# A change to a kernel

A Trainium2 kernel in raw Bass. Each change is traced through the code before it is run; then its result is given, and at the end why.

## The inputs

From the reference program:

~~~python
kernel_name = 'mk_seq_postln_d1_jaxref_r4_444ed0'
_drawn_inputs = setup_inputs
def setup_inputs(seed: int=0):
    np.random.seed(seed)
    _w = jnp.asarray
    def _L0_attn_setup():
        import jax, jax.numpy as jnp
        import numpy as np
        STAGES = 3
        CAUSAL = True
        def sine_positional_encoding(T, D, dtype=jnp.float32):
            pos = jnp.arange(T, dtype=dtype)[:, None]
            i = jnp.arange(D)[None, :]
            angle = pos / jnp.power(jnp.asarray(10000.0, dtype), (2 * (i // 2)).astype(dtype) / D)
            return jnp.where(i % 2 == 0, jnp.sin(angle), jnp.cos(angle))
        key = jax.random.key(seed)
        kX, kWp, kbp, kWf, kbf = jax.random.split(key, 5)
        B, T, D = (4, 1024, 256)
        X = jax.random.normal(kX, (B, T, D), dtype=jnp.float32)
        Wp = jax.random.normal(kWp, (D, (STAGES + 1) * D), dtype=jnp.float32) / np.sqrt(D)
        bp = jnp.zeros(((STAGES + 1) * D,), dtype=jnp.float32)
        Wf = jax.random.normal(kWf, (D, STAGES * D), dtype=jnp.float32) / np.sqrt(D)
        bf = jnp.zeros((STAGES * D,), dtype=jnp.float32)
        return {'X': X, 'Wp': Wp, 'bp': bp, 'Wf': Wf, 'bf': bf}
    _L0_attn_in = _L0_attn_setup()
    def _L0_ffn_setup():
        import jax, jax.numpy as jnp
        import numpy as np
        DIM = 256
        HIDDEN = 768
        SCALE = 1.0 / 127.0
        def _dequant(w_int, dtype):
            return w_int.astype(dtype) * jnp.asarray(SCALE, dtype)
        key = jax.random.key(seed)
        k_x, k_g, k_u, k_d = jax.random.split(key, 4)
        x = jax.random.normal(k_x, (4, 512, DIM), dtype=jnp.float32)
        w_gate = jax.random.randint(k_g, (HIDDEN, DIM), -127, 128, dtype=jnp.int32)
        w_up = jax.random.randint(k_u, (HIDDEN, DIM), -127, 128, dtype=jnp.int32)
        w_down = jax.random.randint(k_d, (DIM, HIDDEN), -127, 128, dtype=jnp.int32)
        return {'x': x, 'w_gate': w_gate, 'w_up': w_up, 'w_down': w_down}
    _L0_ffn_in = _L0_ffn_setup()
    _d = {'L0_attn_X': _L0_attn_in['X'], 'L0_attn_Wp': _L0_attn_in['Wp'], 'L0_attn_bp': _L0_attn_in['bp'], 'L0_attn_Wf': _L0_attn_in['Wf'], 'L0_attn_bf': _L0_attn_in['bf'], 'L0_ffn_w_gate': _L0_ffn_in['w_gate'], 'L0_ffn_w_up': _L0_ffn_in['w_up'], 'L0_ffn_w_down': _L0_ffn_in['w_down']}
    _x0 = _d['L0_attn_X']
    _d['L0_attn_X'] = jax.random.normal(jax.random.fold_in(jax.random.key(seed), 1), (4, 2048, 256), dtype=_x0.dtype)
    del _x0
    return _d
def setup_inputs(seed=0):
    import zlib
    import numpy as np
    out = dict(_drawn_inputs(seed))
    spreads = {'L0_attn_bp': (0.0, 0.1), 'L0_attn_bf': (0.0, 0.1)}
    factors = {}
    for name, (base, spread) in spreads.items():
        noise = np.random.default_rng([zlib.crc32(name.encode()), seed]).standard_normal(out[name].shape)
        drawn = base * np.exp(spread * noise) if base else spread * noise
        out[name] = jnp.asarray(drawn.astype(out[name].dtype))
    for name, factor in factors.items():
        out[name] = (out[name] * factor).astype(out[name].dtype)
    return out
~~~

## The kernel

This version passes the check below. Parts that the changes do not touch are left out, as marked.

~~~python
from contextlib import ExitStack
import numpy as np
import concourse.bass as bass
from concourse import mybir
F32 = mybir.dt.float32
F16 = mybir.dt.float16
I32 = mybir.dt.int32
F32R = mybir.dt.float32r
ALU = mybir.AluOpType
ACT = mybir.ActivationFunctionType
P = 128
NB, T, D = 4, 2048, 256
NS = 3
# ... lines 14 to 19 stand in the diff
QW = CQ * NB
NSUB, CS = 4, 16
TSLOT = 3
XTS = 3
XSS = 4
PBK = 4
KT = D // P
NL = 2 * P
HID = 768
HM = HID // P
# ... lines 30 to 40 stand in the diff
        def sb(name, shape, dt=F32, scope=ctx):
            return scope.enter_context(nc.sbuf_tensor(name, shape, dt))
        def sem(name):
            return ctx.enter_context(nc.semaphore(name))
        def turned(i):
            return i % 2
        def taps(m):
            return slice(0, P) if turned(m // 2) else slice(P - 1, NL - 1)
# ... lines 49 to 55 stand in the diff
        scl = sb("scl", [P, 3], I32)
        iscl = sb("iscl", [P, 3], I32)
# ... lines 58 to 65 left out
        with ExitStack() as ffn:
            sg = sb("sg", [P, 3, NTOK], F32, ffn)
            hf = sb("hf", [P, 3, NTOK], F32, ffn)
            hh = sb("hh", [P, 2, HM, NTOK], F16, ffn)
# ... lines 70 to 81 stand in the diff
            xr = sb("xr", [P, 2, NB, D], F32, ffn)
            wq = sb("wq", [P, 3, 2 * HID], F16, ffn)
            xh = sb("xh", [P, 2, KT, NTOK], F16, ffn)
            xl = sb("xl", [P, 2, KT, NTOK], F16, ffn)
            x1 = sb("x1", [P, 2, NB, D], F32, ffn)
            x1n = sb("x1n", [P, 3, NB, D], F32, ffn)
        xs = sb("xs", [P, XSS, 2, KT, P], F32R)
# ... lines 89 to 94 stand in the diff
        yh1 = sb("yh1", [P, NA, W], F16)
        yl1 = sb("yl1", [P, NA, W], F16)
# ... lines 97 to 105 stand in the diff
        wu = wq[:, 1].rearrange("p (k h) -> p k h", k=KT)
# ... lines 107 to 126 stand in the diff
        f_hi = sem("f_hi")
        f_rows = sem("f_rows")
        f_stored = sem("f_stored")
        wfx_ready = sem("wfx_ready")
        xt_in = [sem(f"xt_in{k}") for k in range(XTS)]
# ... lines 132 to 136 left out
        proj_used = sem("proj_used")
# ... lines 138 to 143 left out
        norm_sum = sem("norm_sum")
# ... lines 145 to 147 left out
        yh_ready = sem("yh_ready")
# ... lines 149 to 163 stand in the diff
        id_in = sem("id_in")
        w_in = [sem(f"w_in{k}") for k in range(2)]
        w_cast = sem("w_cast")
        xr_in = [sem(f"xr_in{k}") for k in range(2)]
        x1_ready = sem("x1_ready")
# ... lines 169 to 189 left out
        xview = X.rearrange("b (a t) d -> t a b d", t=P)
# ... lines 191 to 202 stand in the diff
            return 16 * (m // 2 + 1)
        def add_x(eng, k):
            eng.tensor_tensor(x1[:, k % 2].rearrange("p b (g c) -> p b g c", g=NG),
                              y[:, :, k, :].rearrange("p g (c b) -> p b g c", b=NB),
                              xr[:, k % 2].rearrange("p b (g c) -> p b g c", g=NG), ALU.add).then_inc(x1_ready, 1)
# ... lines 208 to 211 left out
        with nc.Block() as block:
# ... lines 213 to 219 stand in the diff
                    src = bass.AP(tensor=fscr_ap.tensor, offset=(i * D + g * CG + j * CS) * (2 * NL),
                                  ap=[[2, P], [2 * NL, CS], [1, 2 * P]])
                    sp.dma_start(toep[:, slot(s)], src).then_inc(toep_in[slot(s)], 16)
                def load_piece(q):
                    src = bass.AP(tensor=fscr_ap.tensor, offset=q * CQ * (2 * NL), ap=[[2, P], [2 * NL, CQ], [1, 2 * P]])
                    sp.dma_start(toep[:, 0, q % 2 * CQ:(q % 2 + 1) * CQ], src).then_inc(piece_in[q % 2], 16)
# ... lines 226 to 235 stand in the diff
                for m in range(2 * NA):
                    p, a = m // NA, m % NA
                    if m + XTS < 2 * NA:
                        sp.wait_ge(x_lo, NB * (m + 1))
# ... lines 240 to 268 left out
                sp.wait_ge(g_out[1], NA // 2 * 48)
# ... lines 270 to 275 stand in the diff
                            sp.wait_ge(toep_done, 2 * s + 2)
                            load_filter(s + TSLOT)
                        if u < NU - 1:
                            if u < NU - NG:
                                sp.wait_ge(sq_done, NG * NSEG + u * NSEG + 2 * j + 2)
# ... lines 281 to 299 stand in the diff
                for k in range(3):
                    sp.wait_ge(x1_ready, k + 1)
# ... lines 302 to 310 left out
            def _(pe):
                def project(n):
# ... lines 313 to 316 left out
                    for k in range(KT):
                        if n == 0:
                            pe.wait_ge(wp_lo, k + 1)
                        for q, (hx, hw) in enumerate(((0, 0), (0, 1), (1, 0))):
                            mm = pe.matmul(b_proj[n % PBK][:, :], xs[:, n % XSS, hx, k, :],
                                           wps[:, hw, k, p * 512:(p + 1) * 512],
                                           start=(k == 0 and q == 0), stop=(k == KT - 1 and q == 2))
                    mm.then_inc(proj_done, 1)
                def state(u, k):
                    n = u * NE + k
                    e0 = k if turned(u // NG) else NA - 1 - k
# ... lines 328 to 339 stand in the diff
                    s = u * NSUB + q // 2
                    if part == 0:
                        if m < NQ + 2:
                            pe.wait_ge(piece_in[q % 2], (m // 2 + 1) * 16)
# ... lines 344 to 388 stand in the diff
                    if k >= 1:
                        pe.wait_ge(xl_ready, k * KT)
                    for t in range(KT):
                        for b in range(NB):
                            mm = pe.transpose(b_t[t][:, b * P:(b + 1) * P], x1n[:, k % 3, b, t * P:(t + 1) * P], ident[:])
# ... lines 394 to 402 left out
                def gate_part(k, m):
                    if m >= 2 or k >= 1:
                        pe.wait_ge(sg_ready, k * HM + m - 1)
                    ffn_up(k, m, wg, b_g[m % 2]).then_inc(g_done, 1)
# ... lines 407 to 422 left out
                for n in range(NT):
                    project(n)
                    if n == 5:
                        pe.wait_ge(s_wf, 48)
                        for m in range(6):
                            for h in range(2):
# ... lines 429 to 452 stand in the diff
                            state(u, k)
                        if k == 0 and 1 <= u < NU:
                            toeplitz(u, NQ - 1, 1)
                        if u + 1 < NU:
                            if k % 2:
# ... lines 458 to 486 stand in the diff
                for k in range(NA):
# ... lines 488 to 500 left out
            def _(act):
                def split(n):
                    m, b = n // NB, n % NB
                    if b == 0:
# ... lines 505 to 511 stand in the diff
                def first_squares(s):
                    act.wait_ge(proj_used, NB * (2 * s + 2))
                    for g in range(NG):
                        if NG * s + g:
# ... lines 516 to 527 stand in the diff
                        if u >= 2:
                            act.wait_ge(st_done, (u - 1) * NE)
                    if u * NQ + q >= 1:
                        act.wait_ge(yl_ready, u * NQ + q)
                    cols = slice(q * QW, (q + 1) * QW)
                    nc.scalar.activation(b_y[:, :].rearrange("p (a w) -> p a w", w=QW), y[:, u % NG, :, cols], ACT.Copy,
                                         scale=scale(u)).then_inc(ys_ready, 1)
                    nc.scalar.activation(yh[u % 2][:, :, cols], y[:, u % NG, :, cols], ACT.Copy,
                                         scale=scale(u)).then_inc(yh_ready, 1)
                def evacuate(u, q):
                    m = u * NQ + q
# ... lines 539 to 545 stand in the diff
                    nc.scalar.activation(gate[:, 2 * s:2 * s + 2], y[:, u % NG, 2 * s:2 * s + 2], ACT.Square,
                                         accum_out=nrm[:, u % NG, s:s + 1]).then_inc(sq_done, 1)
                def cast(e):
                    act.wait_ge(w_in[e % 2], (e // 2 + 1) * 16)
                    nc.scalar.activation(wq[:, e // 2, e % 2 * HID:(e % 2 + 1) * HID], wi[:, e % 2], ACT.Copy).then_inc(
# ... lines 551 to 578 left out
                for n in range(NT):
                    split(n)
                    if n == 0:
# ... lines 582 to 584 left out
                        act.dma_start(wp[:, :, 512:1024], WP[:, :, 512:1024]).then_inc(wp_in, 16)
                    if n == 6:
# ... lines 587 to 610 stand in the diff
                        h = (n - 42) // 8
# ... lines 612 to 618 stand in the diff
                    if n == 2:
                        first_squares(NSEG - 1)
# ... lines 621 to 625 left out
                high(1, 0)
# ... lines 627 to 637 stand in the diff
                            high(u + 2, 0)
# ... lines 639 to 644 left out
                        if k in (0, 2, 4) and 0 <= u - 1 < NU - NG:
                            square(u - 1, 5 + k // 2)
# ... lines 647 to 657 stand in the diff
                    silu(k, 1)
# ... lines 659 to 675 left out
            def _(dve):
# ... lines 677 to 680 left out
                def collect(n):
# ... lines 682 to 687 left out
                    if p == 0:
# ... lines 689 to 692 left out
                        nc.vector.tensor_tensor(
                            st[:, s, 0].rearrange("p g (c b) -> p (g c) b", b=NB)[:, :, b],
                            src[:, D:2 * D], bp[:, D:2 * D], ALU.add).then_inc(proj_used, 1)
                    else:
                        nc.vector.tensor_tensor(
                            st[:, s].rearrange("p s g (c b) -> p (s g c) b", b=NB)[:, :, b],
# ... lines 699 to 705 stand in the diff
                                            ALU.logical_shift_right).then_inc(ebits_ready, 1)
                    dve.wait_ge(ebits_ready, u + 1)
                    k = u % 3
                    nc.vector.tensor_scalar(scl[:, k:k + 1], ebits[:], -float(1 << 23), float(199 << 23),
                                            ALU.mult, ALU.add)
                    nc.vector.tensor_scalar(iscl[:, k:k + 1], ebits[:], float(1 << 23), float(55 << 23),
# ... lines 712 to 725 stand in the diff
                        dve.wait_ge(toep_out, NQ * (u + 1))
                    dve.wait_ge(r_done, n + 1)
# ... lines 728 to 730 left out
                def low(u, q):
# ... lines 732 to 787 left out
                for n in range(NT):
# ... lines 789 to 791 left out
                    if n == 5:
                        dve.wait_ge(s_wf, 48)
                        for m in range(6):
                            dve.wait_ge(f_done, m // 3 * 3 + 3)
                            nc.vector.tensor_scalar(ftmp[:, m * P:(m + 1) * P], bank[m // 3][:, m % 3 * P:(m % 3 + 1) * P],
                                                    bfc[:, m:m + 1], None, ALU.add).then_inc(f_tmp, 1)
                    if n == 7:
                        for m in range(6):
# ... lines 800 to 805 stand in the diff
                    if n == 5:
                        factors(0)
                    if n == 8:
                        factors(1)
# ... lines 810 to 817 stand in the diff
                            factors(u + 2)
                        if k <= 1 and u >= 1:
# ... lines 820 to 852 stand in the diff
                    product(k, 1)
# ... lines 854 to 865 left out
                sum2(NA - 1)
# ... lines 867 to 879 stand in the diff
                    else:
                        pool.wait_ge(z_done, u * NE + a)
# ... lines 882 to 885 left out
                def add(k):
                    pool.wait_ge(xr_in[k % 2], (k // 2 + 1) * 16)
                    add_x(nc.gpsimd, k)
                def root(slot, count):
                    pool.wait_ge(mean_ready, count)
                    nc.gpsimd.tensor_tensor(rs[:, slot], mv[:, slot, :, 1], epst[:], ALU.add).then_inc(var_ready, 1)
                    nc.gpsimd.tensor_tensor(nb[:, slot], mv[:, slot, :, 0], minus[:], ALU.mult).then_inc(neg_ready, 1)
                    pool.wait_ge(var_ready, count)
                    nc.gpsimd.tensor_tensor(rs[:, slot], rs[:, slot], mhalf[:], ALU.pow).then_inc(root_ready, 1)
                    pool.wait_ge(root_ready, count)
                    pool.wait_ge(neg_ready, count)
                    nc.gpsimd.tensor_tensor(nb[:, slot], nb[:, slot], rs[:, slot], ALU.mult).then_inc(rstd, 1)
                def low_h(k, m):
# ... lines 899 to 924 stand in the diff
                    low_h(k, 0)
# ... lines 926 to 940 left out
def tables():
    k = np.arange(P)
# ... lines 943 to 968 stand in the diff
    arrays = {
        "XT": X.reshape(NB, NA, P, KT, P).transpose(4, 3, 1, 0, 2),
        "X": X,
        "WP": np.asarray(L0_attn_Wp)[:, cols].reshape(KT, P, (NS + 1) * D).transpose(1, 0, 2),
        "BP": np.asarray(L0_attn_bp)[cols],
# ... lines 974 to 980 stand in the diff
        "WDT": np.asarray(L0_ffn_w_down).T.reshape(HM, P, D).transpose(1, 0, 2),
# ... lines 982 to 991 left out
~~~

## The check

Each version is built for the chip and then run in the instruction-level simulator with its race detector on. The run must end, and the outputs must be finite and agree with the reference within bounds. A version can fail by a data race, a semaphore race, a deadlock, NaN or inf, wrong values, a read of memory that it has not written, or a refusal by the build. The simulator fills memory that was never written with NaN and refuses most reads of bytes that still belong to an earlier tile.

## Change 1, to the kernel above

~~~diff
--- before.py
+++ after.py
@@ -14,6 +14,8 @@
 NA = T // P
 NG, CG = 4, 64
 W = NB * CG
+KEEP = 47
+NF = P // 2
 NU = NS * NG
 NE = NA - 1
 NQ, CQ = 8, 8
@@ -30,11 +32,10 @@
 NTOK = NB * P
 NSEG = 8
 EPS = 1e-5
-BSC = 2.0 ** -3
 XS = 2.0 ** 10
 HS = 2.0 ** -2
 QS = 1.0 / 127.0
-def program(nc, XT, X, WP, BP, WF, BFC, BFR, POSR, EF, EI, STEP, SEL, ONES, IDENT, WGT, WUT, WDT, OUT):
+def program(nc, XT, X, WP, BP, WF, BFC, BFR, POSR, CM, CB, EF, EI, ONES, IDENT, WGT, WUT, WDT, OUT):
     fscr_ap = nc.dram_tensor("filter_rows", [NS * D, NL * 2], F16).ap()
     gate_ap = nc.dram_tensor("gates", [NS, NA, P, NG * W], F32).ap()
     with ExitStack() as ctx:
@@ -49,7 +50,6 @@
         bank = [ctx.enter_context(nc.psum_tensor(f"bank{i}", [P, 512], F32)) for i in range(8)]
         y = sb("y", [P, NG, NA, W])
         ones = sb("ones", [P, P])
-        pb = sb("pb", [P, 2, W], F16)
         nrm = sb("nrm", [P, NG, NSEG])
         total = sb("total", [P, 1])
         ebits = sb("ebits", [P, 1], I32)
@@ -70,12 +70,12 @@
             hl = sb("hl", [P, 2, HM, NTOK], F16, ffn)
             zz = sb("zz", [P, NB, D], F32, ffn)
             oo = sb("oo", [P, 2, NB, D], F32, ffn)
-        ef = sb("ef", [P, NA, 4, P], F16)
+        ef = sb("ef", [P, NA, 2, P], F16)
         ei = sb("ei", [P, 2, T])
-        step = sb("step", [P, NE, P], F16)
-        sel = sb("sel", [P, NA, P], F16)
-        wfx = sb("wfx", [P, NU, 2, 2, CG])
-        bfr = sb("bfr", [P // 2, NS * D])
+        wfx = sb("wfx", [P, NU, 2, CG])
+        bfr = sb("bfr", [P, NS * D])
+        prod = sb("prod", [P, 3, 2, W])
+        xt = sb("xt", [P, XTS, KT, NB, P])
         with ExitStack() as ffn:
             ident = sb("ident", [P, P], F32, ffn)
             wi = sb("wi", [P, 2, HID], I32, ffn)
@@ -89,6 +89,10 @@
         bp = sb("bp", [P, (NS + 1) * D])
         posr = sb("posr", [P, 2, 2, P])
         bfc = sb("bfc", [P, NS * D // P])
+        cb = sb("cb", [P, 4])
+        cm = sb("cm", [P, 2, 2, P])
+        wf = sb("wf", [P, 2, NS * D])
+        spare = sb("spare", [P, 512])
         yh0 = sb("yh0", [P, NA, W], F16)
         yl0 = sb("yl0", [P, NA, W], F16)
         toep = sb("toep", [P, TSLOT, CS, 2 * P], F16)
@@ -97,9 +101,6 @@
         with nc.sbuf_tensor("wps", [P, 2, KT, (NS + 1) * D], F32R) as wps:
             pass
         gate = sb("gate", [P, NA, W])
-        prod = sb("prod", [P, 2, 2, 2, W])
-        gz = sb("gz", [P, 3, 2, W])
-        pv = sb("pv", [P // 2, W])
         yh, yl = (yh0, yh1), (yl0, yl1)
         junk = yl1[:, 0:NA // NSEG]
         wg = wq[:, 0].rearrange("p (k h) -> p k h", k=KT)
@@ -107,20 +108,18 @@
         wd = wq[:, 2].rearrange("p (k h) -> p k h", k=HM)
         wp = toep[:, 0].rearrange("p c l -> p (c l)").bitcast(F32).rearrange("p (k e) -> p k e", k=KT)
         st = toep[:, 1:3].rearrange("p u c l -> p (u c l)").bitcast(F32).rearrange("p (n s g w) -> p n s g w", n=2, s=2, g=NG)
-        xt = [v.rearrange("p (k b t) -> p k b t", k=KT, b=NB) for v in (
-            prod[:, 0].rearrange("p r j w -> p (r j w)"), prod[:, 1].rearrange("p r j w -> p (r j w)"),
-            gz[:, 0:2].rearrange("p n j w -> p (n j w)"))]
-        wf = yh0[:].rearrange("p a w -> p (a w)").bitcast(F32)[:, 0:2 * NS * D].rearrange("p (h e) -> p h e", h=2)
         frow = yl0[:].rearrange("p a w -> p (a w)")[:, 0:NS * D // P * NL * 2].rearrange("p (m l h) -> p m l h", h=2, l=NL)
         ftmp = yh1[:].rearrange("p a w -> p (a w)").bitcast(F32)[:, 0:NS * D]
-        b_toep, b_state, b_copy, b_out, b_y, b_pre = bank[0], bank[1], bank[2:4], bank[4:6], bank[6], bank[7]
+        b_state, b_out, b_y, b_norm = bank[1], bank[4:6], bank[6], bank[7]
         b_proj = bank[2:6]
-        b_t, b_g, b_u, b_d = (bank[0], bank[6]), (bank[7], bank[2]), (bank[1], bank[3]), (bank[4], bank[5])
+        b_t, b_g, b_u, b_d = (bank[0], bank[6]), (bank[7], bank[2]), (bank[3], bank[1]), (bank[4], bank[5])
         s_wf = sem("s_wf")
         wp_in = sem("wp_in")
         bp_in = sem("bp_in")
         s_tab = sem("s_tab")
         s_ones = sem("s_ones")
+        s_cm = sem("s_cm")
+        c_done = sem("c_done")
         f_done = sem("f_done")
         f_zero = sem("f_zero")
         f_tmp = sem("f_tmp")
@@ -149,15 +148,8 @@
         yl_ready = sem("yl_ready")
         toep_done = sem("toep_done")
         toep_out = sem("toep_out")
-        pre_done = sem("pre_done")
-        pv_ready = sem("pv_ready")
-        pb_zero = sem("pb_zero")
-        pb_hi = sem("pb_hi")
-        pb_ready = sem("pb_ready")
         st_done = sem("st_done")
-        st_copied = sem("st_copied")
         mult_done = sem("mult_done")
-        gz_ready = sem("gz_ready")
         r_done = sem("r_done")
         z_done = sem("z_done")
         gated = sem("gated")
@@ -191,12 +183,15 @@
         oview = OUT.rearrange("b (a t) d -> t a b d", t=P)
         w_src = [w[:, h * n:(h + 1) * n] for w, n in ((WGT, 1), (WUT, 1), (WDT, HM // 2)) for h in range(2)]
         NT = NA * NB
+        c_bank = (bank[6], bank[7], bank[1])
         def scale(u):
             return scl[:, u % 3:u % 3 + 1].bitcast(F32)
         def unscale(u):
             return iscl[:, u % 3:u % 3 + 1].bitcast(F32)
         def slot(s):
             return (s - NSUB) % TSLOT
+        def b_toep(u, q):
+            return bank[2] if u and q % 2 else bank[0]
         def loads(s):
             return 16 * ((s - NSUB - 1) // TSLOT + 1)
         def staged(m):
@@ -213,7 +208,7 @@
             @block.sync
             def _(sp):
                 def load_x(m):
-                    sp.dma_start(xt[m % XTS], XT[:, :, m % NA]).then_inc(xt_in[m % XTS], 16)
+                    sp.dma_start(xt[:, m % XTS], XT[:, :, m % NA]).then_inc(xt_in[m % XTS], 16)
                 def load_filter(s):
                     u, j = s // NSUB, s % NSUB
                     i, g = u // NG, u % NG
@@ -226,10 +221,15 @@
                 def load_gate(u, q):
                     sp.dma_start(gate[:, 4 * q:4 * q + 4], gate_ap[u // NG, 4 * q:4 * q + 4, :, u % NG * W:(u % NG + 1) * W]
                                  .rearrange("a p w -> p a w")).then_inc(gate_in[q], 16)
+                def load_rows(k):
+                    sp.dma_start(xr[:, k % 2], xview[:, k]).then_inc(xr_in[k % 2], 16)
+                def load_weights(e):
+                    sp.dma_start(wi[:, e % 2].rearrange("p (k h) -> p k h", k=w_src[e].shape[1]), w_src[e]).then_inc(
+                        w_in[e % 2], 16)
                 load_x(0)
                 sp.wait_ge(wp_in, 16)
                 load_x(1)
-                sp.dma_start(wf, WF).then_inc(s_wf, 16)
+                sp.dma_start(wf[:], WF).then_inc(s_wf, 16)
                 sp.dma_start(posr[:], POSR).then_inc(s_wf, 16)
                 sp.dma_start(bfc[:], BFC).then_inc(s_wf, 16)
                 load_x(2)
@@ -270,6 +270,12 @@
                 load_filter(NSUB + 2)
                 load_gate(0, 3)
                 for u in range(NU):
+                    if u == NU - 2:
+                        load_rows(0)
+                        load_weights(0)
+                        load_weights(1)
+                        load_rows(1)
+                        sp.dma_start(ident[:], IDENT).then_inc(id_in, 16)
                     for j in range(4):
                         s = NSUB * (u + 1) + j
                         if s + TSLOT < NU * NSUB:
@@ -281,19 +287,9 @@
                             else:
                                 sp.wait_ge(gated, u * NA + 4 * j + 4)
                             load_gate(u + 1, j)
-                def load_rows(k):
-                    sp.dma_start(xr[:, k % 2], xview[:, k]).then_inc(xr_in[k % 2], 16)
-                def load_weights(e):
-                    sp.dma_start(wi[:, e % 2].rearrange("p (k h) -> p k h", k=w_src[e].shape[1]), w_src[e]).then_inc(
-                        w_in[e % 2], 16)
                 def store(k):
                     sp.wait_ge(oo_ready, k * NB + NB + 1)
                     sp.dma_start(oview[:, k], oo[:, k % 2]).then_inc(out_done[k % 2], 16)
-                load_rows(0)
-                load_weights(0)
-                load_weights(1)
-                load_rows(1)
-                sp.dma_start(ident[:], IDENT).then_inc(id_in, 16)
                 for e in range(2, 6):
                     sp.wait_ge(w_cast, e - 1)
                     load_weights(e)
@@ -328,12 +324,10 @@
                     if k == 0:
                         pe.wait_ge(yl_ready, NQ * (u + 1))
                     if n >= 1:
-                        pe.wait_ge(st_copied, n)
-                    for q, (e, v) in enumerate(((0, yh), (0, yl), (2, yh))):
-                        for h in range(2):
-                            mm = pe.matmul(b_state[:, h * W:(h + 1) * W], ef[:, e0, e + h, :], v[u % 2][:, k, :],
-                                           start=(k == 0 and q == 0 and h == 0),
-                                           stop=(k == NE - 1 and q == 2), skip_group_check=True)
+                        pe.wait_ge(mult_done, n)
+                    for q, (e, v) in enumerate(((0, yh), (0, yl), (1, yh))):
+                        mm = pe.matmul(b_state[:, 0:W], ef[:, e0, e, :], v[u % 2][:, k, :],
+                                       start=(k == 0 and q == 0), stop=(k == NE - 1 and q == 2), skip_group_check=True)
                     mm.then_inc(st_done, 1)
                 def toeplitz(u, q, part):
                     m = u * NQ + q
@@ -344,45 +338,32 @@
                         elif q % 2 == 0:
                             pe.wait_ge(toep_in[slot(s)], loads(s))
                         pe.wait_ge(yl_ready, m + 1)
+                        if m == NQ + 1:
+                            pe.wait_ge(proj_used, 2 * NT)
                         if m >= 1:
-                            pe.wait_ge(toep_out, m)
+                            pe.wait_ge(toep_out, m if m <= NQ else m - 1)
                     for c in range(part * CQ // 2, (part + 1) * CQ // 2):
                         lag = toep[:, slot(s) if u else 0, q % 2 * CQ + c, :].rearrange("p (t h) -> p h t", h=2)
                         cols = slice((q * CQ + c) * NB, (q * CQ + c + 1) * NB)
-                        dst = b_toep[:, c * 64:(c + 1) * 64]
+                        dst = b_toep(u, q)[:, c * 64:(c + 1) * 64]
                         pe.matmul(dst, lag[:, 0], yh[u % 2][:, :, cols], start=True, stop=False)
                         pe.matmul(dst, lag[:, 0], yl[u % 2][:, :, cols], start=False, stop=False)
                         mm = pe.matmul(dst, lag[:, 1], yh[u % 2][:, :, cols], start=False, stop=True)
                     if part == 1:
                         mm.then_inc(toep_done, 1)
-                def prefix(u, p, chunks):
-                    pe.wait_ge(yl_ready, u * NQ + 2 * p + 2)
-                    if p == 0 and u >= 1:
-                        pe.wait_ge(pv_ready, u)
-                    cols = slice(p * W // 4, (p + 1) * W // 4)
-                    for a in chunks:
-                        for v in (yh, yl):
-                            mm = pe.matmul(b_pre[:, cols], step[:, a, :], v[u % 2][:, a, cols],
-                                           start=(a == 0 and v is yh), stop=(a == NE - 1 and v is yl))
-                    if p == 3 and a == NE - 1:
-                        mm.then_inc(pre_done, 1)
                 def norm(u):
                     pe.wait_ge(sq_done, NG * NSEG if u < NG else NG * NSEG + (u - NG + 1) * NSEG)
-                    pe.matmul(b_pre[:, W:W + NSEG], ones[:], nrm[:, u % NG, :],
+                    pe.matmul(b_norm[:, 0:NSEG], ones[:], nrm[:, u % NG, :],
                               start=True, stop=True).then_inc(norm_done, 1)
                 def readout(u, a):
                     n = u * NE + a - 1
                     e0 = NA - 1 - a if turned(u // NG) else a
-                    dst = b_out[n % 2][:, 0:W]
                     if n >= 2:
                         pe.wait_ge(z_done, n - 1)
-                    if a == 1:
-                        pe.wait_ge(pb_ready, u + 1)
-                    pe.matmul(dst, sel[:, a, :], pb[:, u % 2, :], start=True, stop=False)
-                    pe.wait_ge(gz_ready, n + 1)
+                    pe.wait_ge(mult_done, n + 1)
                     for h in range(2):
-                        mm = pe.matmul(dst, ei[:, h, e0 * P:(e0 + 1) * P], gz[:, n % 3, h, :],
-                                       start=False, stop=(h == 1))
+                        mm = pe.matmul(b_out[n % 2][:, 0:W], ei[:, h, e0 * P:(e0 + 1) * P], prod[:, n % 3, h, :],
+                                       start=(h == 0), stop=(h == 1))
                     mm.then_inc(r_done, 1)
                 def transposes(k):
                     pe.wait_ge(x1n_ready, k * NB + NB)
@@ -429,24 +410,29 @@
                                 mm = pe.matmul(bank[m // 3][:, m % 3 * P:(m % 3 + 1) * P], wf[:, h, m * P:(m + 1) * P],
                                                posr[:, turned(m // 2), h, :], start=(h == 0), stop=(h == 1))
                             mm.then_inc(f_done, 1)
+                    if 14 <= n < 14 + NS:
+                        i = n - 14
+                        pe.wait_ge(s_cm, 48)
+                        pe.wait_ge(f_tmp, 6)
+                        for r in range(2):
+                            for h in range(2):
+                                mm = pe.matmul(c_bank[i][:, r * D:(r + 1) * D], cm[:, h, r, :], wf[:, h, i * D:(i + 1) * D],
+                                               start=(h == 0), stop=(h == 1))
+                        mm.then_inc(c_done, 1)
                 pe.wait_ge(wp_lo, 3)
                 pe.wait_ge(s_ones, 16)
-                pe.wait_ge(s_tab, 112)
+                pe.wait_ge(s_tab, 64)
+                pe.wait_ge(wfx_ready, 2 * NS)
                 for n in range(NT):
                     project(NT + n)
                     if n == 5:
                         norm(0)
-                        pe.wait_ge(f_tmp, 6)
                     if n == 8:
                         pe.wait_ge(norm_sum, 1)
                         norm(1)
                     if n % 6 == 4 and 1 <= n // 6 <= NQ:
                         toeplitz(0, n // 6 - 1, 0)
                         toeplitz(0, n // 6 - 1, 1)
-                    if n % 12 == 4 and 1 <= n // 12 <= 4:
-                        if n == 16:
-                            pe.wait_ge(norm_sum, 2)
-                        prefix(0, n // 12 - 1, range(NE))
                 for u in range(NU + 1):
                     for k in range(NA):
                         if u < NU and k < NE:
@@ -458,29 +444,23 @@
                                 toeplitz(u + 1, k // 2, 0)
                             elif k:
                                 toeplitz(u + 1, k // 2 - 1, 1)
-                            if k == 3 and u + 2 < NU:
-                                pe.wait_ge(norm_sum, u + 3)
-                            if k == NA - 1:
-                                prefix(u + 1, 3, range(NE))
-                            elif k >= 3:
-                                prefix(u + 1, (k - 3) // 4, range((k - 3) % 4 * 4, min((k - 3) % 4 * 4 + 4, NE)))
                         if k == 1 and u + 2 < NU:
-                            pe.wait_ge(pv_ready, u + 1)
+                            pe.wait_ge(norm_sum, u + 2)
                             norm(u + 2)
-                        if k == 9 and u == NU - 1:
+                        if k == 11 and u == NU - 1:
                             pe.wait_ge(id_in, 16)
+                            pe.wait_ge(toep_out, NU * NQ)
                             transposes(0)
-                        if k == 13 and u == NU - 1:
+                        if k == 14 and u == NU - 1:
                             pe.wait_ge(w_cast, 6)
-                            pe.wait_ge(pv_ready, NU)
+                            pe.wait_ge(norm_sum, NU)
                             gate_part(0, 0)
                         if k >= 2 and u < NU:
                             readout(u, k - 1)
                         if k == NA - 1 and u == NU - 1:
-                            pe.wait_ge(st_copied, NU * NE)
                             up_part(0, 0)
+                            gate_part(0, 1)
                             pe.wait_ge(mult_done, NU * NE)
-                            gate_part(0, 1)
                             up_part(0, 1)
                         if k == 0 and u >= 1:
                             readout(u - 1, NA - 1)
@@ -505,7 +485,7 @@
                         act.wait_ge(xt_in[m % XTS], (m // XTS + 1) * 16)
                     if n >= XSS:
                         act.wait_ge(proj_done, n - XSS + 1)
-                    src = xt[m % XTS][:, :, b, ::-1] if n < NT else xt[m % XTS][:, :, b, :]
+                    src = xt[:, m % XTS][:, :, b, ::-1] if n < NT else xt[:, m % XTS][:, :, b, :]
                     nc.scalar.activation(xs[:, n % XSS, 0], src, ACT.Copy).then_inc(x_hi, 1)
                 def weights(ks, cols):
                     nc.scalar.activation(wps[:, 0, ks, cols], wp[:, ks, cols], ACT.Copy).then_inc(wp_hi, 1)
@@ -516,12 +496,6 @@
                             act.wait_ge(sq_done, NG * s + g)
                         nc.scalar.activation(junk, y[:, g, 2 * s:2 * s + 2, :], ACT.Square,
                                              accum_out=nrm[:, g, s:s + 1]).then_inc(sq_done, 1)
-                def copy(u, k):
-                    n = u * NE + k
-                    act.wait_ge(st_done, n + 1)
-                    if n >= 2:
-                        act.wait_ge(mult_done, n - 1)
-                    nc.scalar.copy(b_copy[n % 2][:, :], b_state[:, :]).then_inc(st_copied, 1)
                 def high(u, q):
                     if q == 0:
                         act.wait_ge(scale_ready, u + 1)
@@ -539,7 +513,7 @@
                     act.wait_ge(toep_done, m + 1)
                     nc.scalar.activation(
                         y[:, u % NG, :, q * QW:(q + 1) * QW].rearrange("p a (c b) -> p c a b", b=NB),
-                        b_toep[:, :].rearrange("p (c a b) -> p c a b", c=CQ, b=NB), ACT.Copy,
+                        b_toep(u, q)[:, :].rearrange("p (c a b) -> p c a b", c=CQ, b=NB), ACT.Copy,
                         scale=unscale(u)).then_inc(toep_out, 1)
                 def square(u, s):
                     act.wait_ge(gated, u * NA + 2 * s + 2)
@@ -587,24 +561,15 @@
                         act.wait_ge(wp_in, 32)
                         weights(slice(0, 2), slice(512, 1024))
                         act.dma_start(ones[:], ONES).then_inc(s_ones, 16)
-                        act.dma_start(bfr[:], BFR.partition_broadcast(P // 2)).then_inc(s_tab, 16)
+                        act.dma_start(bfr[:], BFR.partition_broadcast(P)).then_inc(s_cm, 16)
+                        act.dma_start(cb[:], CB).then_inc(s_cm, 16)
+                        act.dma_start(cm[:], CM).then_inc(s_cm, 16)
                     if n == 8:
                         act.wait_ge(f_zero, 1)
                         for m in range(6):
                             act.wait_ge(f_tmp, m + 1)
                             nc.scalar.activation(frow[:, m, taps(m), 0], ftmp[:, m * P:(m + 1) * P],
                                                  ACT.Copy).then_inc(f_hi, 1)
-                    if n == 12:
-                        for i in range(NS):
-                            sign_a = -1.0 if turned(i) else 1.0
-                            for r, j, h, sign in ((0, 0, 0, sign_a), (0, 1, 1, 1.0), (1, 0, 1, -1.0), (1, 1, 0, sign_a)):
-                                nc.scalar.activation(
-                                    wfx[:, i * NG:(i + 1) * NG, r, j, :],
-                                    wf[:, h, i * D:(i + 1) * D].rearrange("p (u c) -> p u c", c=CG),
-                                    ACT.Copy, scale=sign).then_inc(wfx_ready, 1)
-                    if n == 18:
-                        act.dma_start(step[:], STEP).then_inc(s_tab, 16)
-                        act.dma_start(sel[:], SEL).then_inc(s_tab, 16)
                     if n in (26, 34):
                         act.dma_start(ef[:, (n - 26):(n - 18)], EF[:, (n - 26):(n - 18)]).then_inc(s_tab, 16)
                     if n in (42, 50):
@@ -612,7 +577,7 @@
                         act.dma_start(ei[:, h], EI[:, h]).then_inc(s_tab, 16)
                     if n % 8 == 7 and n >= 15:
                         first_squares(n // 8 - 1)
-                act.wait_ge(wfx_ready, 12)
+                act.wait_ge(wfx_ready, 2 * NS)
                 act.wait_ge(f_done, 6)
                 for n in range(NT):
                     split(NT + n)
@@ -627,11 +592,6 @@
                 act.wait_ge(proj_used, 2 * NT)
                 for u in range(NU + 1):
                     for k in range(NA):
-                        if u < NU and k < NE:
-                            copy(u, k)
-                        if k == 0 and u < NU:
-                            act.wait_ge(pv_ready, u + 1)
-                            nc.scalar.activation(pb[0:64, u % 2], pv[:], ACT.Copy).then_inc(pb_hi, 1)
                         if k % 2 and k < NA - 1 and u + 1 < NU:
                             high(u + 1, (k + 1) // 2)
                         if k == NA - 1 and u + 2 < NU:
@@ -647,11 +607,11 @@
                         if u == NU - 1:
                             if 1 <= k <= 6:
                                 cast(k - 1)
-                            if k == 8:
+                            if k == 9:
                                 norm1(0, range(NB))
-                            if k == 10:
+                            if k == 11:
                                 split_x(0)
-                            if k == 12:
+                            if k == 13:
                                 norm1(1, range(NB))
                 for k in range(NA):
                     silu(k, 0)
@@ -699,7 +659,7 @@
                             src[:, :], bp[:, 2 * D:4 * D], ALU.add).then_inc(proj_used, 1)
                 def factors(u):
                     dve.wait_ge(norm_done, u + 1)
-                    nc.vector.tensor_reduce(total[:], b_pre[:, W:W + NSEG], mybir.AxisListType.X,
+                    nc.vector.tensor_reduce(total[:], b_norm[:, 0:NSEG], mybir.AxisListType.X,
                                             ALU.add).then_inc(norm_sum, 1)
                     dve.wait_ge(norm_sum, u + 1)
                     nc.vector.tensor_scalar(ebits[:], total[:].bitcast(I32), 24, None,
@@ -712,14 +672,25 @@
                                             ALU.mult, ALU.add).then_inc(scale_ready, 1)
                 def multiply(u, k):
                     n = u * NE + k
-                    dve.wait_ge(st_copied, n + 1)
-                    if n >= 2:
-                        dve.wait_ge(gz_ready, n - 1)
+                    dve.wait_ge(st_done, n + 1)
+                    if n >= 3:
+                        dve.wait_ge(r_done, n - 2)
                     nc.vector.tensor_tensor(
-                        prod[:, n % 2].rearrange("p r j (c b) -> p r j c b", b=NB),
-                        b_copy[n % 2][:, :].rearrange("p (r c b) -> p r c b", r=2, b=NB).unsqueeze(2).broadcast_to(
-                            [P, 2, 2, CG, NB]),
-                        wfx[:, u].unsqueeze(4).broadcast_to([P, 2, 2, CG, NB]), ALU.mult).then_inc(mult_done, 1)
+                        prod[:, n % 3].rearrange("p r (c b) -> p r c b", b=NB),
+                        b_state[:, 0:W].rearrange("p (c b) -> p c b", b=NB).unsqueeze(1).broadcast_to([P, 2, CG, NB]),
+                        wfx[:, u].unsqueeze(3).broadcast_to([P, 2, CG, NB]), ALU.mult).then_inc(mult_done, 1)
+                def coefficients(i):
+                    dve.wait_ge(c_done, i + 1)
+                    if i == 0:
+                        dve.wait_ge(s_cm, 48)
+                    for r in range(2):
+                        sign = r == 1 and turned(i)
+                        nc.vector.scalar_tensor_tensor(
+                            out=wfx[:, i * NG:(i + 1) * NG, r, :],
+                            in0=bfr[:, i * D:(i + 1) * D].rearrange("p (g c) -> p g c", c=CG),
+                            scalar=cb[:, 2 * turned(i) + r:2 * turned(i) + r + 1],
+                            in1=c_bank[i][:, r * D:(r + 1) * D].rearrange("p (g c) -> p g c", c=CG),
+                            op0=ALU.mult, op1=ALU.subtract if sign else ALU.add).then_inc(wfx_ready, 1)
                 def gather(u, a):
                     n = u * NE + a - 1
                     if a == 1:
@@ -800,6 +771,8 @@
                             dve.wait_ge(f_hi, m + 1)
                             nc.vector.tensor_tensor(frow[:, m, taps(m), 1], ftmp[:, m * P:(m + 1) * P],
                                                     frow[:, m, taps(m), 0], ALU.subtract).then_inc(f_rows, 1)
+                    if 16 <= n < 16 + NS:
+                        coefficients(n - 16)
                 dve.wait_ge(f_stored, 16)
                 for n in range(NT):
                     collect(NT + n)
@@ -810,8 +783,7 @@
                     if n % 6 == 2 and 1 <= n // 6 <= NQ:
                         low(0, n // 6 - 1)
                 dve.wait_ge(x_lo, 2 * NT)
-                dve.wait_ge(wfx_ready, 12)
-                dve.wait_ge(pb_zero, 1)
+                dve.wait_ge(wfx_ready, 2 * NS)
                 for u in range(NU + 1):
                     for k in range(NA):
                         if k == 2 and u + 2 < NU:
@@ -820,33 +792,14 @@
                             gather(u - 1, NA - 2 + k)
                         if k >= 3 and u < NU:
                             gather(u, k - 2)
-                        if k == 1 and u < NU:
-                            dve.wait_ge(pb_hi, u + 1)
-                            nc.vector.tensor_tensor(pb[32:64, u % 2], pv[32:64, :], pb[32:64, u % 2],
-                                                    ALU.subtract).then_inc(pb_ready, 1)
-                        if k == 0 and u < NU:
-                            i, g = u // NG, u % NG
-                            dve.wait_ge(pre_done, u + 1)
-                            if u == 0:
-                                dve.wait_ge(s_tab, 112)
-                            nc.vector.scalar_tensor_tensor(
-                                out=pv[:].rearrange("p (c b) -> p c b", b=NB),
-                                in0=b_pre[0:64, 0:W].rearrange("p (c b) -> p c b", b=NB), scalar=BSC,
-                                in1=bfr[:, i * D + g * CG:i * D + (g + 1) * CG].unsqueeze(2).broadcast_to(
-                                    [P // 2, CG, NB]), op0=ALU.mult, op1=ALU.mult).then_inc(pv_ready, 1)
+                        if u < NU and k < NE:
+                            multiply(u, k)
                         if k % 2 == 0 and u + 1 < NU:
                             low(u + 1, k // 2)
-                        if u < NU and k < NE:
-                            multiply(u, k)
                         if u == NU - 1:
-                            if k in (5, 8):
-                                t = (k - 5) // 3
-                                dve.wait_ge(xr_in[t], 16)
-                                dve.wait_ge(gated, u * NA + t + 1)
-                                add_x(nc.vector, t)
                             if k in (6, 9):
                                 stats1((k - 6) // 3, (k - 6) // 3 + 1)
-                            if k == 11:
+                            if k == 13:
                                 low_x(0)
                 for k in range(NA):
                     product(k, 0)
@@ -867,13 +820,6 @@
                 stats2(NA - 1, 2 * NA)
             @block.gpsimd
             def _(pool):
-                def combine(u, k):
-                    n = u * NE + k
-                    pool.wait_ge(mult_done, n + 1)
-                    if n >= 3:
-                        pool.wait_ge(r_done, n - 2)
-                    nc.gpsimd.tensor_tensor(gz[:, n % 3], prod[:, n % 2, 0], prod[:, n % 2, 1],
-                                            ALU.add).then_inc(gz_ready, 1)
                 def apply(u, a):
                     if a == 0:
                         pool.wait_ge(toep_out, NQ * (u + 1))
@@ -899,26 +845,25 @@
                     pool.wait_ge(hh_ready, k * HM + m + 1)
                     nc.gpsimd.tensor_tensor(hl[:, k % 2, m, :], hf[:, m % 3, :], hh[:, k % 2, m, :],
                                             ALU.subtract).then_inc(hl_ready, 1)
-                nc.gpsimd.memset(pb[:], 0.0).then_inc(pb_zero, 1)
                 pool.wait_ge(const_ready, 1)
                 for n in range(2 * NT):
                     m, b = n // NB, n % NB
-                    src = xt[m % XTS][:, :, b, ::-1] if n < NT else xt[m % XTS][:, :, b, :]
+                    src = xt[:, m % XTS][:, :, b, ::-1] if n < NT else xt[:, m % XTS][:, :, b, :]
                     pool.wait_ge(x_hi, n + 1)
                     nc.gpsimd.tensor_tensor(xs[:, n % XSS, 1], src, xs[:, n % XSS, 0].bitcast(F32),
                                             ALU.subtract).then_inc(x_lo, 1)
                 first_applied = ([], [], [], [0], [1], [2], [3, 4], [5], [6], [7, 8]) + tuple([k - 1] for k in range(10, NA))
                 for u in range(NU + 1):
                     for k in range(NA):
-                        if u < NU and k < NE:
-                            combine(u, k)
                         if k == 0 and u >= 1:
                             apply(u - 1, NA - 1)
                         for a in first_applied[k] if u == 0 else [k - 1]:
                             if u < NU and a >= 0:
                                 apply(u, a)
-                        if u == NU - 1 and k in (7, 10):
-                            root(0, (k - 7) // 3 + 1)
+                        if u == NU - 1 and k in (4, 7):
+                            add((k - 4) // 3)
+                        if u == NU - 1 and k in (8, 11):
+                            root(0, (k - 8) // 3 + 1)
                 pool.wait_ge(x1n_ready, NB)
                 add(2)
                 for k in range(NA):
@@ -943,26 +888,32 @@
     period = np.power(np.float32(10000.0), (2 * k).astype(np.float32) / np.float32(D)).astype(np.float32)
     t = np.arange(T)
     lag_angle = (t[:P, None].astype(np.float32) / period[None, :]).astype(np.float32).astype(np.float64)
-    angle = (t[:, None] - (T - 1) / 2) / period[None, :].astype(np.float64)
+    posr = np.stack([np.sin(lag_angle).T, np.cos(lag_angle).T], 1).astype(np.float32)
+    rate = 1 / period.astype(np.float64)
+    n = NF - KEEP
+    even, cheb = (2 * np.arange(n)[::-1] + 1) / (2 * n - 1), np.cos(np.pi * (2 * np.arange(n) + 1) / (4 * n))
+    rate_new = np.concatenate([rate[:KEEP], 0.93 * rate[KEEP - 1] * (0.7 * even + 0.3 * cheb / cheb[0])])
+    old, new = np.outer(t, rate), np.outer(t, rate_new)
+    span = np.concatenate([np.cos(new), np.sin(new)], 1)
+    given = np.concatenate([np.sin(old), np.cos(old), np.ones((T, 1))], 1)
+    mix = np.linalg.lstsq(span, given, rcond=None)[0]
+    mc, ms = mix[:NF], mix[NF:]
+    both = np.stack([np.concatenate([mc, mc]), np.concatenate([ms, ms])], 0)
+    cm = both[:, :, :2 * P].reshape(2, P, 2, P).transpose(3, 2, 0, 1).astype(np.float32)
+    cb = np.stack([both[0, :, -1], both[1, :, -1], both[0, :, -1], -both[1, :, -1]], 1).astype(np.float32)
+    angle = np.outer(t - (T - 1) / 2, rate_new)
     sin, cos = np.sin(angle), np.cos(angle)
-    posr = np.stack([np.sin(lag_angle).T, np.cos(lag_angle).T], 1).astype(np.float32)
-    high = [x.astype(np.float16) for x in (cos, sin)]
-    low = [(x - h.astype(np.float64)).astype(np.float16) for x, h in zip((cos, sin), high)]
-    ef = np.stack(high + low, 0).reshape(4, NA, P, P).transpose(2, 1, 0, 3)
-    ei = np.stack([sin.T, cos.T], 1).astype(np.float32)
-    row = np.arange(P)
-    step = np.zeros((P, NE, P), np.float16)
-    sel = np.zeros((P, NA, P), np.float16)
-    for a in range(NA):
-        if a < NE:
-            step[:, a, (row < P // 2) & (row % 32 < NA) & (row % 32 > a)] = 1
-        sel[[a, 32 + a], a, :] = 1 / BSC
-    return np.stack([posr, posr[:, :, ::-1]], 1), np.ascontiguousarray(ef), ei, step, sel
+    osc = np.concatenate([cos, sin], 1)
+    high = osc.astype(np.float16)
+    low = (osc - high.astype(np.float64)).astype(np.float16)
+    ef = np.stack([high, low], 0).reshape(2, NA, P, P).transpose(2, 1, 0, 3)
+    ei = np.stack([np.concatenate([cos, -sin], 1).T, np.concatenate([sin, cos], 1).T], 1).astype(np.float32)
+    return np.stack([posr, posr[:, :, ::-1]], 1), cm, cb, np.ascontiguousarray(ef), ei
 def kernel(L0_attn_X, L0_attn_Wp, L0_attn_bp, L0_attn_Wf, L0_attn_bf, L0_ffn_w_gate, L0_ffn_w_up, L0_ffn_w_down):
     import concourse.bacc as bacc
     from concourse.bass_utils import run_bass_kernel_spmd
     X = np.asarray(L0_attn_X)
-    posr, ef, ei, step, sel = tables()
+    posr, cm, cb, ef, ei = tables()
     wf = np.asarray(L0_attn_Wf)
     bf = np.asarray(L0_attn_bf)
     cols = np.concatenate([np.arange(i * D, (i + 1) * D) for i in (0, 2, 1, 3)])
@@ -974,7 +925,7 @@
         "WF": np.stack([wf[0::2], wf[1::2]], 1),
         "BFC": bf.reshape(NS * D // P, P).T,
         "BFR": bf,
-        "POSR": posr, "EF": ef, "EI": ei, "STEP": step, "SEL": sel,
+        "POSR": posr, "CM": cm, "CB": cb, "EF": ef, "EI": ei,
         "ONES": np.ones((P, P), np.float32), "IDENT": np.eye(P, dtype=np.float32),
         "WGT": np.asarray(L0_ffn_w_gate).T.reshape(KT, P, HID).transpose(1, 0, 2),
         "WUT": np.asarray(L0_ffn_w_up).T.reshape(KT, P, HID).transpose(1, 0, 2),
~~~

### Trace

1. Hunks in order.
- KEEP=47, NF=64; BSC, STEP, SEL, pb, gz, pv go; CM, CB come.
- `ef` becomes [P,NA,2,P]; `wfx` [P,NU,2,CG]; `bfr` 128 partitions; `prod` [P,3,2,W] and `xt` become tensors allocated before the second ffn scope.
- New `cb`, `cm`, `wf` (own tensor), `spare`, after `bfc`.
- Banks: b_state 1, b_out 4-5, b_y 6, b_norm 7; b_u becomes (3,1); c_bank (6,7,1); b_toep(u,q) is bank 2 for u>0 and odd q, else bank 0.
- Semaphores s_cm, c_done added; pre_done, pv_ready, pb_*, st_copied, gz_ready removed.
- SP: first FFN loads move to u == NU-2.
- PE: state, toeplitz, norm, readout rewritten; coefficient matmuls at n=14..16; prefix gone; FFN start reordered.
- ACT: copy, wfx building, pb gone; s_cm DMAs; norm1/split_x later.
- DVE: multiply reads bank 1; coefficients; add_x removed.
- Pool: combine gone; add(0), add(1) at k=4, 7; root at k=8, 11.
- tables: filters refitted on 64 rates.

2. SBUF layout. A closed `ExitStack` frees its bytes, so later tensors alias it. Second scope: ident 512, wi 6144, xr 8192, wq 9216, xh 4096, xl 4096, x1 8192, x1n 12288 = 52736 bytes, if no unseen line adds to it. After it: xs 8192, bp 4096, posr 2048, bfc 24, cb 16, cm 2048, wf 6144, spare 2048 = 24616 without padding, then yh0 8192 (to about 32808), yl0 (to about 41000), toep slot 0 (to about 49192), slot 1.
So ident, wi, xr (0–14848) lie on xs, bp, posr, bfc, cb, cm; wq (14848–24064) on cm, wf, spare; xh, xl (24064–32256) on spare and yh0; x1 (32256–40448) on the tail of yh0 and on yl0; x1n (40448–52736) on yl0's tail, toep slot 0 and part of slot 1. Growth: xt +12288, new tensors +10.2K, prod −2K, ef −4K... in bytes ef −8192, step −3840, sel −4096, wfx −6144, gz −6144, pb −1024, pv −1024. Net change is negative; space closes.

3. Early SP loads at u=10. Are xs, bp, posr, bfc, cb, cm dead? SP has passed `sp.wait_ge(gated, 9*16+16)` in u=9, long after `act.wait_ge(proj_used, 2 * NT)` and `dve.wait_ge(wfx_ready, 6)`. Ordered. cast(0..5) at u=11 writes wq over wf and cm, dead since c_done; `spare` keeps yh0 almost out of wq (24064 < about 24616).

4. Counts. s_cm: three DMAs, 48, waited by PE and DVE. s_tab: ef twice, ei twice = 64; matches. wfx_ready: 3×2 = 6. ACT issues s_cm DMAs at n=6, PE waits at n=14, no cycle.

5. c_bank. bank 6, 7 are outside b_proj (2–5). Bank 1 is read by DVE for ftmp; `pe.wait_ge(f_tmp, 6)` closes it. r=1 with `start=True` clears the bits of r=0 only after r=0 has finished. coefficients has one PSUM input (in1), bfr and cb on 128 partitions from 0: legal. `pe.wait_ge(wfx_ready, 6)` precedes norm(0) on bank 7; ACT waits the same before high writes bank 6. norm(1) waits norm_sum 1; norm(u+2) waits norm_sum u+2, the read of norm(u+1). Closed.

6. State and multiply. state(n) waits mult_done n, multiply(n) waits st_done n+1, so bank 1 alternates strictly. k=0 has start=True; the read in mid-group is synchronised. prod slot n%3: multiply(n) waits r_done n-2 (readout n-3). PE order u=0: state(k), readout(k-1) at k≥2 with index k-2, needing mult_done k-1. multiply(3) needs readout index 0, issued at k=2. At u=1,k=0: state(15) first, then readout index 14; multiply(15) needs index 12, issued at k=14. No cycle. DVE gather(u,k-2) at k needs index k-3, issued at k-1. Closed.

7. Toeplitz banks. m≤8 all on bank 0 with wait m. m=9 on bank 2 waits proj_used 128 (b_proj[0]) and toep_out 8. m=10, bank 0, waits 9, the evacuation of m=8; m=11 waits 10, evacuation of m=9. Last, m=95 waits 94. Evacuation reads bank by the same function. Closed.

8. FFN start banks. transposes(0) writes banks 0 and 6 after `toep_out, 96`; evacuate 95 follows toep_done 96, which follows yl_ready 96, the last reader of b_y. gate_part(0,0) bank 7 after norm_sum 12; up_part(0,0) bank 3, idle since projection; gate_part(0,1) bank 2 after toep_out 96; up_part(0,1) bank 1 after mult_done 180. All ordered.

9. Pool add(0) at u=11, k=4. It reads y[:, :, 0, :] and xr, writes x1[:,0]. The removed DVE form waited `gated, u*NA+t+1`; the pool form is
`pool.wait_ge(xr_in[k % 2], (k // 2 + 1) * 16)` then `add_x(nc.gpsimd, k)`.
Who last writes y[:, 3, 0]? apply(11, 0), issued at k=1 on pool; the increment `gated` is what square waits on, so apply is the producer (its body, lines 882–885, is left out). Between apply(11,0) and add(0) stand apply 1, 2, 3, whose printed wait is `z_done, u*NE+a` only. xr_in was raised at u=10 by a DMA and knows nothing of apply(11,0). The gather behind z_done waits toep_out and r_done; lines 728–730 are left out. Nothing printed carries `gated` ≥ 177 to pool at that point. The Trainium skill, GPSIMD Engine Reference, warns that consecutive Pool instructions are not a completion barrier; root shows this kernel waiting on its own pool increments for each read-after-write. add(2) after the loop stands behind `pool.wait_ge(x1n_ready, NB)`, which in the old code descended from DVE's gated wait for t=0 only... for add(2), the chain passes through ACT and root's self-waits at k=10, which follow apply(11,2) in pool completion. So self-waits elsewhere cover add(2). For add(0) the first pool self-wait is root at k=8, after it.

10. Indirect cover for add(0)? SP waits `gated` only for u<11 loads (`u < NU - 1`). ACT square runs only for u-1 < NU-NG. PE and DVE print no gated wait now. So no other engine learns of apply(11,0) before k=4, and the read of y has no ordering edge. add(1) at k=7 against apply(11,1) is the same.

11. x1 write over yl0/yh0 tail. Last readers: state(10,14), toeplitz of u=10. apply(11,3) waits z_done 168, after r_done, after those matmuls in PE order. Closed. norm1 writes x1n over toep slots 0, 1: s=47 uses slot 1, done at toeplitz(11,7,1), before readouts that lead to root. Closed.

12. Numerics. The refit with 64 rates by least squares: 47 kept rates exact, 17 low ones cover slow terms and the constant; the sign handling for turned stages (cb column −ms, subtract) gives −(wf·cm + bias term), consistent. Accuracy cannot be settled by reading; wrong values are possible but come only at the end.

13. Weighing. Banks, counts and aliases close. The open fault is add(0) on pool reading y rows written by apply(11,0) with the `gated` wait dropped; it holds on every schedule unless the left-out lines of apply wait on `gated`. It is met before any output comparison. The forecast is a data race on y, with wrong values second.

Verdict before the run: it fails with a data race (chance of passing: 36 in 100).

### Result

The version failed with a data race.

~~~text
RaceCondition: Single-core race (core 0)
READ(y) without proper synchronization with prior op WRITE(y) which is Pool instruction #310, but this READ is only synchronized with Pool instructions through #297.
Prior Instruction I-12896 :  PL TensorTensor wait:S[gate_in0]>=192 out=[dt.float32@y_set+12288:[[16384, 128], [1, 256]]] in=[dt.float32@y_set+12288:[[16384, 128], [1, 256]], dt.float32@gate_set:[[4096, 128], [1, 256]]] op=AluOpType.mult  update:S[gated]++1
Current Instruction I-12904 :  PL TensorTensor wait:S[xr_in0]>=16 out=[dt.float32@x1_set:[[2048, 128], [1, 1024]]] in=[dt.float32@y_set:[[16384, 128], [1, 4], [4096, 4], [4, 64]], dt.float32@xr_set:[[2048, 128], [1, 1024]]] op=AluOpType.add  update:S[x1_ready]++1
~~~

## Trying a fix

Step 9 found it. WRITE(y) #310, at y_set+12288 (group 3, row 0), is apply(11,0). The READ is add(0), which waits only `S[xr_in0]>=16` and is synchronized through #297. A `gated` wait inside `add` supplies the missing completion.

~~~diff
--- before.py
+++ after.py
@@ -832,4 +832,5 @@
                 def add(k):
                     pool.wait_ge(xr_in[k % 2], (k // 2 + 1) * 16)
+                    pool.wait_ge(gated, (NU - 1) * NA + k + 1)
                     add_x(nc.gpsimd, k)
                 def root(slot, count):
~~~

`gated` reaches 177 with apply(11,0) and 178 with apply(11,1), each issued before its add, so the wait orders the read of y and cannot block forever. The largest count is 192 at k=15, after all applies. Buffers and banks do not change. The main remaining risk is a later fault that the race hid, above all the accuracy of the refitted 64 rates, or an overlap tied to left-out lines. Chance of passing: 80 in 100.

The patched version passed the check.

The pass shows the race on `y` gone, with the refit and the early adds kept; the patched version was not run on a chip. The wait is real order, so it cures the fault. It gives up only the freedom to start an add before its apply completes. For add(2) onward it is likely redundant. No run tested add(1) alone, and "192 at k=15" guesses at left-out calls.

## Why change 1 failed

The deciding rule comes from the message: in this check a Pool read of a Pool write needs a semaphore chain or an explicit drain, and queue order does not count. In the passing kernel, DVE's `dve.wait_ge(gated, u * NA + t + 1)` supplied that chain before the first two `add_x` calls.

The Trainium skill, GPSIMD Engine Reference, states stale reads for partitions that a different core wrote. Both operands here span 128 partitions from 0, so each core rereads its own partitions. Harm on a chip is therefore unsettled (not run).

The trace in hindsight. Step 9 decided it, and the message confirms that apply's left-out lines give no cover.

Step 9's "root's self-waits at k=10" is the old schedule; the changed code has k=8 and 11. Its citation of the skill omits the different-core condition. Step 2's "ef −4K" is −8192, corrected in place. Step 3's "almost out of wq" is wrong by its own numbers: wq ends at 24064 and yh0 starts at about 24616, so yh0 lies wholly outside wq.

Step 10's "add(1) … is the same" rested on left-out `stats1`. If `stats1` waits on `x1_ready`, `z_done` for apply(11,5) likely covers add(1) (not run). Step 8's "last reader of b_y" rested on left-out `low`.

The doubt about wrong values is settled: the patched version keeps the refit and passes the check.

To carry over. When an instruction moves onto the engine that produces its input, list the waits it had on the old engine and check that a wait on the producer's semaphore, or on one whose increment is ordered after the producer's completion, or an explicit drain after the producer, still precedes it. Pool queue order did not replace the `gated` wait in this check.
